# A change to a kernel

A Trainium2 kernel in raw Bass. Each change is traced through the code before it is run; then its result is given, and at the end why.

## The inputs

The reference program's inputs, by name, type and shape:

~~~text
L0_attn_x: float32 [2, 2048, 256]
L0_attn_W1_q: float32 [512, 64]
L0_attn_W2_q: float32 [512, 64]
L0_attn_W1_k: float32 [256, 64]
L0_attn_W2_k: float32 [256, 64]
L0_attn_W_v: float32 [256, 256]
L0_attn_b_v: float32 [256]
L0_attn_W_o: float32 [256, 256]
L0_attn_b_o: float32 [256]
L0_ffn_gate_w: float32 [16, 256]
L0_ffn_gate_b: float32 [16]
L0_ffn_We1: float32 [16, 256, 128]
L0_ffn_be1: float32 [16, 128]
L0_ffn_We2: float32 [16, 128, 256]
L0_ffn_be2: float32 [16, 256]
L0_ffn_We3: float32 [16, 256, 128]
L0_ffn_be3: float32 [16, 128]
L0_ffn_ws1: float32 [256, 256]
L0_ffn_bs1: float32 [256]
L0_ffn_ws2: float32 [256, 256]
L0_ffn_bs2: float32 [256]
L0_ffn_ws3: float32 [256, 256]
L0_ffn_bs3: float32 [256]
~~~

## The kernel

This version passes the check below. Parts that the changes do not touch are left out, as marked.

~~~python
from collections import namedtuple
from contextlib import ExitStack
import concourse.bass as bass
from concourse import mybir
FP32 = mybir.dt.float32
FP16 = mybir.dt.float16
BF16 = mybir.dt.bfloat16
I32 = mybir.dt.int32
ALU = mybir.AluOpType
ACT = mybir.ActivationFunctionType
AX = mybir.AxisListType.X
P = 128
BATCH, T, D = 2, 2048, 256
DC = D // P
TILES = BATCH * T // P
BT = 4
BLOCKS = TILES // BT
BW = BT * P
EPS = 1e-5
E, G, TOPK, INTER = 16, 4, 2, 128
SHARED = 2 * INTER
ROUND = 4
SLOT_TILES = -(-((TOPK * TILES * P + E * (P - 1)) // P) // ROUND) * ROUND
TO_WHOLE = 1.5 * 2.0 ** 23
LOWEST = -3.0e38
H, PL = 16, 6
DH = D // H
HG = 4
GROUPS = H // HG
HR = P // HG
QW = 512
QC = T // QW
KT = T // P
SCALE = 6.0 ** -0.5
def dma_rows(ap):
    return ap.rearrange("(n p) d -> p n d", p=P)
def over_partitions(ap, n, *shape):
    flat = ap.rearrange("(o n) -> o n", o=1) if len(ap.shape) == 1 else ap.rearrange("(o e) i -> o e i", o=1)
    return flat.to_broadcast([n, *shape])
class Core:
    pass
def setup(nc, core, x_dram, ctx):
    sb = lambda name, shape, dt=FP32: ctx.enter_context(nc.sbuf_tensor(name, shape, dt))
    core.x = sb("x_res", [P, TILES, D])
    core.ident = sb("ident", [P, P])
    core.ident16 = sb("ident16", [P, P], FP16)
    core.before = sb("before", [P, P], BF16)
    core.ones = sb("ones", [P, P], BF16)
    core.falling = sb("falling", [P, E])
    core.lower4 = sb("lower4", [P, G, G])
    core.full_tiles = sb("full_tiles", [P, TILES])
    core.tile_id = sb("tile_id", [P, SLOT_TILES])
    core.row_id = sb("row_id", [P, P])
    core.part_id = sb("part_id", [P, 1])
    core.tile_of_pair = sb("tile_of_pair", [P, TILES * TOPK])
    core.banks = ctx.enter_context(nc.psum_tensor("banks", [P, 8, 512], FP32))
    core.bank = [core.banks[:, i, :] for i in range(8)]
    x_loaded = ring_semaphores(nc, "x_loaded", BLOCKS)
    with nc.Block() as block:
        filled = nc.alloc_semaphore(name="filled")
        @block.sync
        def _(sp):
            rows = dma_rows(x_dram.rearrange("b t d -> (b t) d"))
            for b in range(BLOCKS):
                sp.dma_start(core.x[:, b * BT:(b + 1) * BT, :], rows[:, b * BT:(b + 1) * BT, :]).then_inc(x_loaded[b], 16)
        @block.gpsimd
        def _(pool):
            pool.memset(core.ident[:], 0.0)
            pool.memset(core.ident16[:], 0.0)
            pool.memset(core.before[:], 1.0)
            pool.memset(core.ones[:], 1.0)
            pool.memset(core.lower4[:], 1.0).then_inc(filled, 1)
            pool.iota(core.falling[:], [[-1, E]], base=E, channel_multiplier=0, allow_small_or_imprecise_dtypes=True)
            pool.iota(core.full_tiles[:], [[P, TILES]], base=0, channel_multiplier=0, allow_small_or_imprecise_dtypes=True)
            pool.iota(core.row_id[:], [[1, P]], base=0, channel_multiplier=0, allow_small_or_imprecise_dtypes=True)
            pool.iota(core.part_id[:], [[0, 1]], base=0, channel_multiplier=1, allow_small_or_imprecise_dtypes=True)
            pool.iota(core.tile_of_pair[:], [[1, TILES], [0, TOPK]], base=0, channel_multiplier=0, allow_small_or_imprecise_dtypes=True)
            pool.iota(core.tile_id[:], [[1, SLOT_TILES]], base=0, channel_multiplier=0, allow_small_or_imprecise_dtypes=True)
            pool.wait_ge(filled, 1)
            for eye in (core.ident, core.ident16):
                pool.affine_select(out=eye[:], in_=eye[:], compare_op=ALU.not_equal, fill=1.0, base=0,
                                   pattern=[[-1, P]], channel_multiplier=1)
            pool.affine_select(out=core.before[:], in_=core.before[:], compare_op=ALU.is_gt, fill=0.0, base=0,
                               pattern=[[1, P]], channel_multiplier=-1)
            pool.affine_select(out=core.lower4[:], in_=core.lower4[:], compare_op=ALU.is_gt, fill=0.0, base=0,
                               pattern=[[1, G], [-1, G]], channel_multiplier=0)
    return x_loaded
def norm_statistics(nc, dve, act, core, s, sem, x_loaded=None):
    if dve is not None:
        n = [0]
        def step(ins):
            n[0] += 1
            ins.then_inc(sem.stat_step, 1)
            dve.wait_ge(sem.stat_step, n[0])
        def block_statistics(i):
            for j in range(BT):
                dve.bn_stats(s.parts[:, bass.ds(i * BT + j, 1), :], core.x[:, bass.ds(i * BT + j, 1), :]
                             .rearrange("p o d -> p (o d)")).then_inc(sem.stats, 1)
# ... lines 99 to 120 left out
def semaphores(nc, tag, names):
    names = names.split()
    return namedtuple("Semaphores", names)(*[nc.alloc_semaphore(name=f"{tag}_{name}") for name in names])
def ring_semaphores(nc, name, n):
    return [nc.alloc_semaphore(name=f"{name}{k}") for k in range(n)]
def give_back(nc, *kinds):
    nc.clear_and_free_semaphores([one for kind in kinds for one in kind])
    nc.all_engine_barrier()
def block_steps(eng, emit, lag):
    for n in range(4):
        emit(n, n % 2, n // 2)
    with eng.Fori(2, BLOCKS // 2) as i:
        for q in range(2):
            emit(i * 2 + q, q, i)
    for n in range(BLOCKS, BLOCKS + lag):
        emit(n, n % 2, n // 2)
def has_block(n, lag):
    return not isinstance(n, int) or 0 <= n - lag < BLOCKS
def after(n, first):
    return not isinstance(n, int) or n >= first
def ffn(nc, core, w, xn_rows, y_slots, tag, x_loaded=None, out=None):
    ctx = ExitStack()
    with ctx:
        sb = lambda name, shape, dt=FP32: ctx.enter_context(nc.sbuf_tensor(f"{tag}_{name}", shape, dt))
        x, bank = core.x, core.bank
# ... lines 146 to 149 left out
        UP = DC * 2 * INTER + 2
# ... lines 151 to 157 left out
        PAIRS = TILES * TOPK
# ... lines 159 to 168 left out
        def ring(n, width):
            at = taken[0]
            taken[0] += n * width
            return rings[:, at:at + n * width].rearrange("p (n w) -> p n w", n=n)
# ... lines 173 to 190 left out
        sem = semaphores(nc, tag, "half_ready gate_loaded shared_loaded experts_loaded "
                         "stat_step stats var_ready root_ready gate_turned gate_ready staged turned "
                         "xnt0_ready xnt1_ready logits_ready logits_kept logits_turned logits_stored "
                         "route_step shifted exp_ready pairs_ready counted slots_ready hot_ready inverted tokens_ready "
                         "up_ready silu_ready lin_ready prod_ready down_ready z_ready z_added bs2_added "
                         "rows_turned rows_kept up_kept down_kept up_done gated_ready prod_done "
# ... lines 197 to 201 left out
        def tile(buf, t):
            return buf[:, bass.ds(t, 1), :].rearrange("p o d -> p (o d)")
# ... lines 204 to 212 left out
        def runs(n, lag):
            return not isinstance(n, int) or 0 <= n - lag < SLOT_TILES
        @block.sync
        def _(sp):
            sp.dma_start(gate_rows, w["gate_w"]).then_inc(sem.gate_loaded, 16)
            for n, name in enumerate(("bs1", "bs3")):
                sp.dma_start(bs_rows[2 * n:2 * n + 2, :], w[name].rearrange("(c p) -> c p", p=P)).then_inc(sem.gate_loaded, 16)
            for n, name in enumerate(("be1", "be3")):
                sp.dma_start(be_rows[n * E:(n + 1) * E, :], w[name]).then_inc(sem.gate_loaded, 16)
            sp.dma_start(gate_b[:], over_partitions(w["gate_b"], P, E)).then_inc(sem.gate_loaded, 16)
            sp.dma_start(bs2[:], over_partitions(w["bs2"], P, D)).then_inc(sem.gate_loaded, 16)
            sp.dma_start(ws13[:, :, 0:SHARED], w["ws1"].rearrange("(c p) f -> p c f", p=P)).then_inc(sem.shared_loaded, 16)
            sp.dma_start(ws13[:, :, SHARED:], w["ws3"].rearrange("(c p) f -> p c f", p=P)).then_inc(sem.shared_loaded, 16)
            sp.dma_start(ws2[:], w["ws2"].rearrange("(c p) d -> p c d", p=P)).then_inc(sem.shared_loaded, 16)
            def store_block(n, q, r):
                sp.wait_ge(sem.staged, n + 1)
                sp.dma_start(dma_rows(xn_rows)[:, bass.ds(n * BT, BT), :], stage[:, q, :, :]).then_inc(stage_stored[q], 16)
            block_steps(sp, store_block, 0)
            for c in range(DC):
                sp.dma_start(w_all[:, :, 2 * c * INTER:(2 * c + 1) * INTER], w["We1"][:, c * P:(c + 1) * P, :].rearrange("e p i -> p e i")
                             ).then_inc(sem.experts_loaded, 16)
                sp.dma_start(w_all[:, :, (2 * c + 1) * INTER:(2 * c + 2) * INTER], w["We3"][:, c * P:(c + 1) * P, :].rearrange("e p i -> p e i")
                             ).then_inc(sem.experts_loaded, 16)
            sp.dma_start(w_all[:, :, UP:UP + D], w["We2"].rearrange("e i d -> i e d")).then_inc(sem.experts_loaded, 16)
            sp.dma_start(w_all[:, :, UP + D:], over_partitions(w["be2"], P, E, D)).then_inc(sem.experts_loaded, 16)
            def store_rows(n, j, r):
                sp.wait_ge(sem.y_ready, n + 1)
                sp.dma_start(y_slots[bass.ds(n * P, P), :], y_rows[:, j, :]).then_inc(row_stored[j], 16)
            expert_steps(sp, store_rows, 0)
            for stored in row_stored:
                sp.wait_ge(stored, 16 * (SLOT_TILES // ROUND))
            if out is not None:
                rows = dma_rows(out.rearrange("b t d -> (b t) d"))
                for g in range(TILES // 8):
                    sp.wait_ge(sem.combined, 8 * (g + 1))
                    sp.dma_start(rows[:, g * 8:(g + 1) * 8, :], x[:, g * 8:(g + 1) * 8, :]).then_inc(sem.out_stored, 16)
                sp.wait_ge(sem.out_stored, 16 * (TILES // 8))
        TO_COUNTS, TO_TOKENS = 2, 3
        @block.tensor
        def _(pe):
# ... lines 253 to 295 left out
            def shared_up(i):
                for f in range(4):
# ... lines 298 to 305 left out
                    last.then_inc(sem.up_ready, 1)
            def shared_pairs(first, end):
                with pe.Fori(first, end) as k:
                    for q in range(2):
                        shared_up(k * 2 + q)
                        shared_down(k * 2 + q - 1)
# ... lines 312 to 318 left out
            pe.matmul(bank[6][:, :], core.before[:], assigned[:], start=True, stop=True)
            pe.matmul(bank[7][:, :], core.ones[:], assigned[:], start=True, stop=True).then_inc(sem.counted, 1)
            shared_pairs(TO_COUNTS, TO_TOKENS)
            pe.wait_ge(sem.hot_ready, 1)
# ... lines 323 to 330 left out
            def emit(n, j, r):
# ... lines 332 to 350 left out
                if runs(n, 2):
# ... lines 352 to 354 left out
                    if after(n, 4):
                        pe.wait_ge(sem.y_ready, n - 3)
                    pe.matmul(bank[4 + m][:, 0:D], prod_t[:, m, :], w_down[:, at, 0:D], start=True, stop=True).then_inc(sem.y_done, 1)
            expert_steps(pe, emit, 2)
        @block.scalar
        def _(act):
# ... lines 361 to 365 left out
            def gate_step(n, q, r):
                if has_block(n, 0):
                    act.wait_ge(sem.turned, n + 1)
                    act.activation(xnt[:, 0, bass.ds(n * BW, BW)], bank[0][:, :], ACT.Copy).then_inc(sem.xnt0_ready, 1)
                if has_block(n, 1):
                    act.wait_ge(sem.logits_ready, n)
                    if after(n, 2):
                        act.wait_ge(sem.logits_turned, n - 1)
                    act.activation(logits_t, bank[2][0:E, :], ACT.Copy).then_inc(sem.logits_kept, 1)
# ... lines 375 to 402 left out
            def emit(n, j, r):
# ... lines 404 to 413 left out
                if runs(n, 1):
# ... lines 415 to 417 left out
                    if after(n, 3):
                        act.wait_ge(sem.prod_done, n - 2)
                    act.activation(gated[:, m, :], bank[2 + m][:, 0:P], ACT.Silu, bias=w_up[:, at, UP - 2:UP - 1]).then_inc(sem.gated_ready, 1)
            expert_steps(act, emit, 1)
        @block.gpsimd
        def _(pool):
            pool.wait_ge(sem.gate_loaded, 16 * 7)
            pool.tensor_scalar(bs2[:], bs2[:], 0.5, 0.0, ALU.mult, ALU.add).then_inc(sem.half_ready, 1)
            pool.wait_ge(sem.half_ready, 1)
            with pool.Fori(0, BLOCKS) as i:
                pool.wait_ge(sem.staged, i + 1)
                part = x[:, bass.ds(i * BT, BT), :]
                pool.tensor_tensor(part, part, bs2[:].rearrange("p (o d) -> p o d", o=1).to_broadcast([P, BT, D]), ALU.add
                                   ).then_inc(sem.bs2_added, 1)
            def shared_block(i):
                pool.wait_ge(sem.silu_ready, 2 * i + 2)
                pool.wait_ge(sem.lin_ready, 2 * i + 2)
                if after(i, 1):
                    pool.wait_ge(sem.down_ready, 2 * i)
                pool.tensor_tensor(s_prod.rearrange("p c n -> p (c n)"), s_silu[:].rearrange("p c n -> p (c n)"),
                                   s_lin[:].rearrange("p c n -> p (c n)"), ALU.mult).then_inc(sem.prod_ready, 1)
            def shared_out(i):
                for j in range(2):
                    pool.wait_ge(sem.z_ready, 2 * i + j + 1)
                    pair = x[:, bass.ds(i * BT + 2 * j, 2), :].rearrange("p n d -> p (n d)")
                    pool.tensor_tensor(pair, pair, z_half[:, j, :], ALU.add).then_inc(sem.z_added, 1)
            pool.wait_ge(sem.bs2_added, BLOCKS)
            for stored in stage_stored:
                pool.wait_ge(stored, 16 * (BLOCKS // 2))
            shared_block(0)
            shared_block(1)
            shared_out(0)
            with pool.Fori(2, BLOCKS) as i:
                shared_block(i)
                shared_out(i - 1)
            shared_out(BLOCKS - 1)
            pool.wait_ge(sem.tokens_ready, 1)
            for n in range(SLOT_TILES):
                if n >= ROUND:
                    pool.wait_ge(sem.rows_turned, n - ROUND + 1)
                pool.indirect_dma_start(out=rows_in[:, n % ROUND, :], out_offset=None, in_=xn_rows,
                                        in_offset=bass.IndirectOffsetOnAxis(ap=token_of[:, n:n + 1], axis=0)
                                        ).then_inc(row_loaded[n % ROUND], 16)
            for stored in row_stored:
                pool.wait_ge(stored, 16 * (SLOT_TILES // ROUND))
            for t in range(TILES):
                if t >= 8:
                    pool.wait_ge(sem.combined, t - 7)
                for k in range(TOPK):
                    pool.indirect_dma_start(out=back[:, 2 * (t % 8) + k, :], out_offset=None, in_=y_slots,
                                            in_offset=bass.IndirectOffsetOnAxis(ap=slots[:, t, k:k + 1], axis=0)
                                            ).then_inc(fetched[t % 8], 16)
        @block.vector
        def _(dve):
            norm_statistics(nc, dve, None, core, s, sem, x_loaded)
            logits = table[0].rearrange("p (t e) -> p t e", e=E)
            def gate_step(n, q, r):
# ... lines 475 to 483 left out
                if has_block(n, 1):
                    dve.wait_ge(sem.turned, n)
                    dve.tensor_copy(xnt[:, 1, bass.ds((n - 1) * BW, BW)], bank[1][:, :]).then_inc(sem.xnt1_ready, 1)
                if has_block(n, 3):
                    dve.wait_ge(sem.logits_turned, n - 2)
# ... lines 489 to 494 left out
            def step(ins):
                n[0] += 1
                ins.then_inc(sem.route_step, 1)
                dve.wait_ge(sem.route_step, n[0])
            def by_expert(tab):
                return tab.rearrange("p (t e) -> p t e", e=E)
            def by_group(tab):
                return tab.rearrange("p (q m) -> p q m", m=E // G)
            def spread(ap, m):
                return ap.rearrange("p (n o) -> p n o", o=1).to_broadcast([P, ap.shape[1], m])
            def rows(ap, r):
                return ap.rearrange("p (o m) -> p o m", o=1).to_broadcast([P, r, ap.shape[1]])
            top, total = col[:, 0, :], col[:, 1, :]
# ... lines 508 to 512 left out
            step(dve.tensor_reduce(top, logits, AX, ALU.max))
            dve.tensor_tensor(by_expert(probs), logits, spread(top, E), ALU.subtract).then_inc(sem.shifted, 1)
            dve.wait_ge(sem.exp_ready, 1)
            step(dve.tensor_reduce(total, by_expert(probs), AX, ALU.add))
# ... lines 517 to 536 left out
            for k, pick in ((0, first), (1, second)):
# ... lines 538 to 542 left out
                if k == 0:
                    step(dve.scalar_tensor_tensor(score, first, LOWEST, score, ALU.mult, ALU.add))
            dve.tensor_tensor(assigned[:], first, second, ALU.add).then_inc(sem.pairs_ready, 1)
            for k, pick in ((0, first), (1, second)):
                step(dve.tensor_tensor(work, pick, probs, ALU.mult))
# ... lines 548 to 556 left out
            step(dve.tensor_tensor(ahead, ahead, per_tile, ALU.subtract))
            step(dve.tensor_tensor(expert_major(work), spread(count, TILES), rows(core.full_tiles[:], E), ALU.is_gt))
            step(dve.tensor_reduce(tiles_of, expert_major(work), AX, ALU.add))
            step(dve.tensor_tensor_scan(tiles_end, core.ones[:, 0:1].to_broadcast([P, E]), tiles_of, 0.0, ALU.mult, ALU.add))
# ... lines 561 to 563 left out
            step(dve.tensor_tensor(offset, bank[6][:, :], offset, ALU.add))
            for k, pick in ((0, first), (1, second)):
                step(dve.tensor_tensor(work, pick, offset, ALU.mult))
                step(dve.tensor_reduce(slots_f[:, k::TOPK], by_expert(work), AX, ALU.add))
# ... lines 568 to 589 left out
            def emit(n, j, r):
                if runs(n, 0):
                    expert = dve.value_load(expert_of[0:1, bass.ds(n, 1)], min_val=0, max_val=E - 1)
                    if after(n, ROUND):
                        dve.wait_ge(sem.y_ready, n - ROUND + 1)
                    dve.tensor_copy(w_down[:, j, :], w_all[:, bass.ds(expert, 1), UP:].rearrange("p o f -> p (o f)")).then_inc(sem.down_kept, 1)
                if runs(n, 2):
                    at, m = (j - 2) % ROUND, (j - 2) % 2
                    dve.wait_ge(sem.y_done, n - 1)
                    dve.wait_ge(sem.down_kept, n - 1)
                    if after(n, ROUND + 2):
                        dve.wait_ge(row_stored[at], 16 * (r if j >= 2 else r - 1))
                    dve.tensor_tensor(y_rows[:, at, :], bank[4 + m][:, 0:D], w_down[:, at, D:], ALU.add).then_inc(sem.y_ready, 1)
                if runs(n, 1):
                    at, m = (j - 1) % ROUND, (j - 1) % 2
                    dve.wait_ge(sem.gated_ready, n)
                    if after(n, 3):
                        dve.wait_ge(sem.y_done, n - 2)
                    dve.scalar_tensor_tensor(prod_t[:, m, :], bank[2 + m][:, P:2 * P], w_up[:, at, UP - 1:UP], gated[:, m, :], ALU.add, ALU.mult
                                             ).then_inc(sem.prod_done, 1)
            expert_steps(dve, emit, 2)
            dve.wait_ge(sem.z_added, 2 * BLOCKS)
            added = [0]
            def combine(t, i):
                xt = tile(x, t)
                dve.wait_ge(fetched[added[0] % 8], 32 * (i + 1))
                dve.scalar_tensor_tensor(xt, back[:, 2 * (added[0] % 8), :], weight[:, 0, bass.ds(t, 1)], xt, ALU.mult, ALU.add
                                         ).then_inc(sem.first_added, 1)
                dve.wait_ge(sem.first_added, t + 1)
                dve.scalar_tensor_tensor(xt, back[:, 2 * (added[0] % 8) + 1, :], weight[:, 1, bass.ds(t, 1)], xt, ALU.mult, ALU.add
                                         ).then_inc(sem.combined, 1)
                added[0] += 1
# ... lines 622 to 625 left out
def attention(nc, core, w, tag):
    q_dram = nc.dram_tensor(f"{tag}_q", (BLOCKS, GROUPS, P, BW), FP16, kind="Internal").ap()
    k_dram = nc.dram_tensor(f"{tag}_k", (BLOCKS, GROUPS, P, BW), FP16, kind="Internal").ap()
    v_dram = nc.dram_tensor(f"{tag}_v", (BLOCKS, GROUPS, BT, P, P), FP32, kind="Internal").ap()
    lines(nc, core, w, f"{tag}_lines", q_dram, k_dram, v_dram)
    attend(nc, core, w, f"{tag}_attend", q_dram, k_dram, v_dram)
def lines(nc, core, w, tag, q_dram, k_dram, v_dram):
    ctx = ExitStack()
    with ctx:
        sb = lambda name, shape, dt=FP32: ctx.enter_context(nc.sbuf_tensor(f"{tag}_{name}", shape, dt))
        x, bank = core.x, core.bank
# ... lines 637 to 640 left out
        w_prev = sb("w_prev", [P, DC, P])
        w_o, b_o = sb("w_o", [P, DC, D]), sb("b_o", [P, D])
        b_v, b_v_wide = sb("b_v", [P, DC]), sb("b_v_wide", [P, DC, P])
        goes_on = sb("goes_on", [P, BLOCKS])
# ... lines 645 to 649 left out
        feats = sb("feats", [P, 2, BT * H, HR], FP16)
        q_out, k_out = sb("q_out", [P, GROUPS, BW], FP16), sb("k_out", [P, GROUPS, BW], FP16)
        v_out = sb("v_out", [P, 2, BT, H, HR])
        sem = semaphores(nc, tag, "weights_loaded stat_step stats var_ready root_ready filled b_wide b_projected b_ready "
# ... lines 654 to 657 left out
        WEIGHTS = 16 * 10
        @block.sync
        def _(sp):
            heads = [(w["W1_q"], 0), (w["W2_q"], 64), (w["W1_k"], 128), (w["W2_k"], 192), (w["W_v"], 256)]
            for weight, at in heads:
                n = weight.shape[1]
                sp.dma_start(w_now[:, :, at:at + n], weight[0:D, :].rearrange("(c p) n -> p c n", p=P)).then_inc(sem.weights_loaded, 16)
            for weight, at in heads[0:2]:
                sp.dma_start(w_prev[:, :, at:at + 64], weight[D:2 * D, :].rearrange("(c p) n -> p c n", p=P)).then_inc(sem.weights_loaded, 16)
            sp.dma_start(w_o[:], w["W_o"].rearrange("(c p) n -> p c n", p=P)).then_inc(sem.weights_loaded, 16)
            sp.dma_start(b_v[:], w["b_v"].rearrange("(c p) -> p c", p=P), allow_slow_non_contiguous=True).then_inc(sem.weights_loaded, 16)
            sp.dma_start(b_o[:], over_partitions(w["b_o"], P, D)).then_inc(sem.weights_loaded, 16)
            def step(n, q, r):
                if has_block(n, 2):
                    sp.wait_ge(sem.q_ready, 2 * (n - 1))
                    sp.sem_inc(sem.store_turn, 1)
                    sp.dma_start(q_dram[bass.ds(n - 2, 1), :, :, :].rearrange("o g p n -> p (o g) n"), q_out[:]).then_inc(sem.q_stored, 16)
                    sp.wait_ge(sem.k_ready, 2 * (n - 1))
                    sp.sem_inc(sem.store_turn, 1)
                    sp.dma_start(k_dram[bass.ds(n - 2, 1), :, :, :].rearrange("o g p n -> p (o g) n"), k_out[:]).then_inc(sem.k_stored, 16)
                if has_block(n, 0):
                    sp.wait_ge(sem.value_ready, BT * n + BT)
                    for j in range(BT):
                        sp.dma_start(v_dram[bass.ds(n, 1), :, j, :, :].rearrange("o g p n -> p (o g) n"),
                                     v_out[:, q, j, :, :].rearrange("p (g h) r -> p g (h r)", g=GROUPS)).then_inc(v_stored[q], 16)
            block_steps(sp, step, 2)
            for stored in v_stored:
                sp.wait_ge(stored, 16 * BT * BLOCKS // 2)
            sp.wait_ge(sem.q_stored, 16 * BLOCKS)
            sp.wait_ge(sem.k_stored, 16 * BLOCKS)
        @block.gpsimd
        def _(pool):
            pool.memset(feats[:], 0.0)
            pool.memset(xt[:], 0.0)
            pool.memset(v_out[:], 1.0)
            pool.memset(goes_on[:], 1.0).then_inc(sem.filled, 1)
            pool.wait_ge(sem.filled, 1)
            pool.memset(goes_on[:, 0:BLOCKS:BLOCKS // BATCH], 0.0).then_inc(sem.filled, 1)
            pool.wait_ge(sem.b_ready, 1)
            def step(n, q, r):
                if has_block(n, 0):
                    pool.wait_ge(sem.staged, n + 1)
                    part = x[:, bass.ds(n * BT, BT), :]
                    pool.tensor_tensor(part, part, b_o[:].rearrange("p (o d) -> p o d", o=1).to_broadcast([P, BT, D]), ALU.add
                                       ).then_inc(sem.bo_added, 1)
                if has_block(n, 1):
                    pool.wait_ge(sem.points_ready, BT * n)
                    if after(n, 2):
                        pool.wait_ge(sem.squared, n - 1)
                    p1, p2 = points[:, 1 - q, :, 0, :, :], points[:, 1 - q, :, 1, :, :]
                    o = other[:].rearrange("p (a h) c -> p a h c", h=H)
                    spread = lambda ap, m: ap.to_broadcast([P, 2 * BT, H, m])
                    pool.tensor_tensor(o[:, :, :, 0:3], p1[:, :, :, 1:4], spread(p2[:, :, :, 0:1], 3), ALU.mult)
                    pool.tensor_tensor(o[:, :, :, 3:5], p1[:, :, :, 2:4], spread(p2[:, :, :, 1:2], 2), ALU.mult)
                    pool.tensor_tensor(o[:, :, :, 5:6], p1[:, :, :, 3:4], p2[:, :, :, 2:3], ALU.mult).then_inc(sem.other_ready, 1)
            block_steps(pool, step, 1)
        @block.tensor
        def _(pe):
            pe.wait_ge(sem.weights_loaded, WEIGHTS)
            pe.wait_ge(sem.b_wide, 1)
            for c in range(DC):
                last = pe.matmul(bank[2][:, 0:D], b_v_wide[:, c, :], w_o[:, c, :], start=(c == 0), stop=(c == DC - 1))
            last.then_inc(sem.b_projected, 1)
            pe.wait_ge(sem.filled, 2)
            pe.wait_ge(sem.b_ready, 1)
            def step(n, q, r):
                if has_block(n, 0):
                    pe.wait_ge(sem.staged, n + 1)
                    if after(n, 1):
                        pe.wait_ge(sem.xt_ready, 2 * n)
                    for c in range(DC):
                        for j in range(BT):
                            last = pe.transpose(bank[c][:, j * P:(j + 1) * P], stage[:, q, j, c * P:(c + 1) * P], core.ident[:])
                    last.then_inc(sem.turned, 1)
                if has_block(n, 2):
                    pe.wait_ge(sem.feats_ready, n - 1)
                    for side, first, signal in ((0, 6, sem.q_turned), (1, 4, sem.k_turned)):
                        if side == 0 and after(n, 3):
                            pe.wait_ge(sem.q_ready, 2 * (n - 2))
                        if side == 1:
                            pe.wait_ge(sem.value_ready, BT * (min(n, BLOCKS) if isinstance(n, int) else n))
                            if after(n, 3):
                                pe.wait_ge(sem.k_ready, 2 * (n - 2))
                        for g in range(GROUPS):
                            turned = bank[first + g // 2].bitcast(FP16)
                            for j in range(BT):
                                at = (g % 2) * BW + j * P
                                last = pe.transpose(turned[:, at:at + P],
                                                    feats[:, side, j * H + g * HG:j * H + (g + 1) * HG, :].rearrange("p h r -> p (h r)"),
                                                    core.ident16[:])
                            if g % 2:
                                last.then_inc(signal, 1)
                if has_block(n, 0):
                    pe.wait_ge(sem.xt_ready, 2 * n + 2)
                    for j in range(BT):
                        if after(n, 1):
                            pe.wait_ge(sem.value_ready, BT * (n - 1) + j + 1)
                        if j >= 2 and after(n, 2):
                            pe.wait_ge(sem.k_ready, 2 * (n - 2) + j - 1)
                        now = lambda c: xt[:, c, 1 + j * P:1 + (j + 1) * P]
                        pe.matmul(bank[2 + j], now(0), w_now[:, 0, :], start=True, stop=False)
                        for c in range(DC):
                            pe.matmul(bank[2 + j][:, 0:P], xt[:, c, j * P:(j + 1) * P], w_prev[:, c, :], start=False, stop=False)
                        pe.matmul(bank[2 + j], now(1), w_now[:, 1, :], start=False, stop=True).then_inc(sem.projected, 1)
            block_steps(pe, step, 2)
        @block.scalar
        def _(act):
            norm_statistics(nc, None, act, core, s, sem)
            act.wait_ge(sem.filled, 2)
            def step(n, q, r):
                if has_block(n, 0):
                    act.wait_ge(sem.turned, n + 1)
                    act.activation(xt[:, :, 0:1], xt[:, :, BW:BW + 1], ACT.Copy, scale=goes_on[:, bass.ds(n, 1)]).then_inc(sem.edge_ready, 1)
                    act.wait_ge(sem.edge_ready, n + 1)
                    for c in range(DC):
                        act.activation(xt[:, c, 1:], bank[c], ACT.Copy).then_inc(sem.xt_ready, 1)
                if has_block(n, 2):
                    for buf, first, turned, stored, signal in ((q_out, 6, sem.q_turned, sem.q_stored, sem.q_ready),
                                                               (k_out, 4, sem.k_turned, sem.k_stored, sem.k_ready)):
                        if after(n, 3):
                            act.wait_ge(stored, 16 * (n - 2))
                        for g in range(2):
                            act.wait_ge(turned, 2 * (n - 2) + g + 1)
                            act.activation(buf[:, 2 * g:2 * g + 2, :].rearrange("p g n -> p (g n)"), bank[first + g].bitcast(FP16), ACT.Copy
                                           ).then_inc(signal, 1)
                if has_block(n, 1):
                    act.wait_ge(sem.squared, n)
                    act.activation(size[:], size[:], ACT.Sqrt).then_inc(sem.size_ready, 1)
                if has_block(n, 0):
                    if after(n, 2):
                        act.wait_ge(sem.other_ready, n - 1)
                        act.wait_ge(sem.squared, n - 1)
                        act.wait_ge(v_stored[q], 16 * BT * r)
                    for j in range(BT):
                        act.wait_ge(sem.projected, BT * n + j + 1)
                        act.activation(points[:, q, j:2 * BT:BT, :, :, :].rearrange("p a b h c -> p a (b h c)"),
                                       bank[2 + j][:, 0:2 * P].rearrange("p (a n) -> p a n", a=2), ACT.Copy).then_inc(sem.points_ready, 1)
                        act.activation(v_out[:, q, j, :, 0:DH], bank[2 + j][:, 2 * P:].rearrange("p (h d) -> p h d", h=H), ACT.Copy
                                       ).then_inc(sem.value_ready, 1)
            block_steps(act, step, 2)
        STEPS = 9
        @block.vector
        def _(dve):
            dve.wait_ge(sem.weights_loaded, WEIGHTS)
            dve.tensor_copy(b_v_wide[:], b_v[:].rearrange("p (c o) -> p c o", o=1).to_broadcast([P, DC, P])).then_inc(sem.b_wide, 1)
            norm_statistics(nc, dve, None, core, s, sem)
            dve.wait_ge(sem.b_projected, 1)
            dve.tensor_tensor(b_o[:], bank[2][:, 0:D], b_o[:], ALU.add).then_inc(sem.b_ready, 1)
            dve.wait_ge(sem.filled, 2)
            def step_block(n, q, r):
                if has_block(n, 0):
                    if after(n, 2):
                        dve.wait_ge(sem.turned, n - 1)
                    for j in range(BT):
                        t = n * BT + j
                        last = dve.tensor_scalar(stage[:, q, j, :], x[:, bass.ds(t, 1), :].rearrange("p o d -> p (o d)"),
                                                 s.mean[:, bass.ds(t, 1)], s.rstd[:, bass.ds(t, 1)], ALU.subtract, ALU.mult)
                    last.then_inc(sem.staged, 1)
                if has_block(n, 1):
                    make_lines(n, 1 - q)
            def make_lines(n, ring):
                done = [0]
                def step(ins):
                    done[0] += 1
                    ins.then_inc(sem.line_step, 1)
                    dve.wait_ge(sem.line_step, (n - 1) * STEPS + done[0])
                dve.wait_ge(sem.points_ready, BT * n)
                if after(n, 2):
                    dve.wait_ge(sem.feats_ready, n - 1)
                p1, p2 = points[:, ring, :, 0, :, :], points[:, ring, :, 1, :, :]
                o = line[:].rearrange("p (a h) c -> p a h c", h=H)
                spread = lambda ap, m: ap.to_broadcast([P, 2 * BT, H, m])
                dve.tensor_tensor(o[:, :, :, 0:3], spread(p1[:, :, :, 0:1], 3), p2[:, :, :, 1:4], ALU.mult)
                dve.tensor_tensor(o[:, :, :, 3:5], spread(p1[:, :, :, 1:2], 2), p2[:, :, :, 2:4], ALU.mult)
                step(dve.tensor_tensor(o[:, :, :, 5:6], p1[:, :, :, 2:3], p2[:, :, :, 3:4], ALU.mult))
                dve.wait_ge(sem.other_ready, n)
                step(dve.tensor_tensor(line[:], line[:], other[:], ALU.subtract))
                step(dve.tensor_tensor(other[:], line[:], line[:], ALU.mult))
                dve.tensor_reduce(size[:], other[:], AX, ALU.add).then_inc(sem.squared, 1)
                dve.wait_ge(sem.size_ready, n)
                step(dve.tensor_scalar(size[:], size[:], 1e-12, None, ALU.max))
                step(dve.reciprocal(inverse[:], size[:]))
                step(dve.tensor_tensor(line[:], line[:], inverse[:].rearrange("p (n o) -> p n o", o=1)
                                       .to_broadcast([P, 2 * BT * H, PL]), ALU.mult))
                lq, lk = line[:, 0:BT * H, :], line[:, BT * H:, :]
                step(dve.tensor_scalar(lk[:, :, 1:5:3], lk[:, :, 1:5:3], -1.0, None, ALU.mult))
                if after(n, 2):
                    dve.wait_ge(sem.k_turned, 2 * (n - 1))
                twice = lambda ap: ap.rearrange("p n (o c) -> p n o c", o=1).to_broadcast([P, BT * H, 2, PL])
                lk = lk[:, :, ::-1]
                q_high = feats[:, 0, :, 0:2 * PL].rearrange("p n (a c) -> p n a c", a=2)
                q_low = feats[:, 0, :, 2 * PL:4 * PL].rearrange("p n (a c) -> p n a c", a=2)
                k_both = feats[:, 1, :, 0:4 * PL].rearrange("p n (a c) -> p n a c", a=2)
                k_high, k_low = k_both[:, :, :, 0:PL], k_both[:, :, :, PL:]
                step(dve.tensor_copy(q_high, twice(lq)))
                step(dve.tensor_copy(k_high, twice(lk)))
                dve.tensor_tensor(q_low, twice(lq), q_high, ALU.subtract)
                dve.tensor_tensor(k_low, twice(lk), k_high, ALU.subtract).then_inc(sem.feats_ready, 1)
                assert done[0] == STEPS
            block_steps(dve, step_block, 1)
    give_back(nc, sem, v_stored)
def attend(nc, core, w, tag, q_dram, k_dram, v_dram):
    ctx = ExitStack()
    with ctx:
        sb = lambda name, shape, dt=FP32: ctx.enter_context(nc.sbuf_tensor(f"{tag}_{name}", shape, dt))
        x, banks = core.x, core.banks
        SLOTS, RING, LAG = 3, 4, 2
        ALL = BATCH * GROUPS
        q_now = sb("q_now", [P, HG, T], FP16)
        k_now = sb("k_now", [P, T], FP16)
        v_now = sb("v_now", [P, KT, P])
        probs = sb("probs", [P, RING, HG, QW])
        w_o = sb("w_o", [P, GROUPS, D])
        sums, below = sb("sums", [P, QW]), sb("below", [P, QW])
        heads = sb("heads", [P, 2, QW])
        score = [banks[:, 2 * n:2 * n + 2, :] for n in range(SLOTS)]
        out_bank, proj_bank = banks[:, 6, :], banks[:, 7, :]
        sem = semaphores(nc, tag, "zeroed w_loaded mask_turn shuffle_turn load_turn scores_ready exp_done masked pv_done sums_kept chain_step heads_ready "
                    "proj_done proj_added")
        q_loaded, kv_loaded = ring_semaphores(nc, f"{tag}_q_loaded", QC), ring_semaphores(nc, f"{tag}_kv_loaded", QC)
        block = ctx.enter_context(nc.Block())
        per_chunk = QW // P
        units = [(qc, kt, max(0, kt - per_chunk * qc) * P) for qc in range(QC) for kt in range(per_chunk * (qc + 1))]
        U = len(units)
        last_of = [max(u for u, v in enumerate(units) if v[0] == qc) for qc in range(QC)]
        diagonal = [u for u, (qc, kt, _) in enumerate(units) if kt >= per_chunk * qc]
        project_at = {10: (3, 0), 11: (3, 1), 12: (0, 0), 13: (0, 1), 21: (1, 0), 22: (1, 1), 33: (2, 0), 34: (2, 1)}
        turn = {3: 0, 0: 1, 1: 2, 2: 3}
        def projected_before(g, qc, half):
            return 2 * (QC * g - 1 + turn[qc]) + half
        def batch_of(g):
            return g // GROUPS
        def groups(eng, emit, end=None):
            emit(0)
            with eng.Fori(1, end or ALL) as g:
                emit(g)
        def later(g):
            return not isinstance(g, int) or g > 0
        @block.sync
        def _(sp):
            sp.wait_ge(sem.zeroed, 1)
            for j in range(HG):
                sp.dma_start(w_o[j * HR:j * HR + DH, :, :], w["W_o"].rearrange("(g j d) n -> j d g n", j=HG, d=DH)[j]
                             ).then_inc(sem.w_loaded, 16)
            def load_q(g, m):
                i, gr = batch_of(g) * QC + m, g % GROUPS
                for j in range(HG):
                    rows = slice(j * HR, (j + 1) * HR)
                    sp.dma_start(q_now[rows, j, m * QW:(m + 1) * QW],
                                 q_dram[bass.ds(i, 1), bass.ds(gr, 1), rows, :].rearrange("o g p n -> p (o g n)")).then_inc(q_loaded[m], 16)
            def load_kv(g, m):
                i, gr = batch_of(g) * QC + m, g % GROUPS
                sp.dma_start(k_now[:, m * QW:(m + 1) * QW],
                             k_dram[bass.ds(i, 1), bass.ds(gr, 1), :, :].rearrange("o g p n -> p (o g n)")).then_inc(kv_loaded[m], 16)
                sp.dma_start(v_now[:, m * BT:(m + 1) * BT, :],
                             v_dram[bass.ds(i, 1), bass.ds(gr, 1), :, :, :].rearrange("o g t p n -> p (o g t) n")).then_inc(kv_loaded[m], 16)
            for m in range(QC):
                load_q(0, m)
                load_kv(0, m)
            with sp.Fori(0, ALL - 1) as g:
                for m in range(QC - 1):
                    sp.wait_ge(sem.scores_ready, 2 * (U * g + last_of[m] + 1))
                    sp.sem_inc(sem.load_turn, 1)
                    load_q(g + 1, m)
                for m in range(QC):
                    sp.wait_ge(sem.pv_done, U * g + last_of[QC - 2] + 1 + (m + 1) * BT)
                    sp.sem_inc(sem.load_turn, 1)
                    load_kv(g + 1, m)
                load_q(g + 1, QC - 1)
        @block.tensor
        def _(pe):
            def half_scores(g, u, half):
                qc, kt, c0 = units[u]
                hu = 2 * u + half
                if u == 0 or units[u - 1][0] != qc:
                    if half == 0:
                        pe.wait_ge(q_loaded[qc], 16 * HG * (g + 1))
                        pe.wait_ge(kv_loaded[qc], 32 * (g + 1))
                older = hu - SLOTS if hu >= SLOTS else max(h for h in range(-SLOTS, 0) if (h + 2 * U) % SLOTS == hu % SLOTS)
                if later(g) or older >= 0:
                    pe.wait_ge(sem.exp_done, 2 * U * g + older + 1)
                for j in range(2):
                    h = 2 * half + j
                    last = pe.matmul(score[hu % SLOTS][:, j, c0:QW], k_now[:, kt * P:(kt + 1) * P],
                                     q_now[:, h, qc * QW + c0:(qc + 1) * QW], start=True, stop=True)
                last.then_inc(sem.scores_ready, 1)
            def weigh(g, u):
                qc, kt, c0 = units[u]
                pe.wait_ge(sem.exp_done, 2 * (U * g + u + 1))
                if u in diagonal:
                    pe.wait_ge(sem.masked, len(diagonal) * g + diagonal.index(u) + 1)
                if kt == 0 and (later(g) or qc > 0):
                    pe.wait_ge(sem.sums_kept, QC * g + qc)
                for h in range(HG):
                    rows = slice(h * HR, (h + 1) * HR)
                    last = pe.matmul(out_bank[rows, c0:QW], v_now[:, kt, rows], probs[:, u % RING, h, c0:QW],
                                     start=(kt == 0), stop=(u == last_of[qc]))
                last.then_inc(sem.pv_done, 1)
            def project(g, qc, half):
                mine = g - 1 if qc == QC - 1 else g
                pe.wait_ge(sem.heads_ready, QC * mine + qc + 1)
                before = projected_before(g, qc, half)
                if later(before):
                    pe.wait_ge(sem.proj_added, before)
                for j in range(2):
                    at = (2 * half + j) * P
                    last = pe.matmul(proj_bank[:, j * D:(j + 1) * D], heads[:, qc % 2, at:at + P],
                                     w_o[:, bass.ds(mine % GROUPS, 1), :].rearrange("p o d -> p (o d)"), start=True, stop=True)
                last.then_inc(sem.proj_done, 1)
            def step(g, u):
                half_scores(g, u, 0)
                half_scores(g, u, 1)
                if u >= LAG:
                    weigh(g, u - LAG)
                elif later(g):
                    weigh(g - 1, U + u - LAG)
                if u in project_at:
                    qc, half = project_at[u]
                    if qc < QC - 1 or later(g):
                        project(g, qc, half)
            def group(g):
                for u in range(U):
                    step(g, u)
            pe.wait_ge(sem.w_loaded, 16 * HG)
            groups(pe, group)
            for u in range(U - LAG, U):
                weigh(ALL - 1, u)
            for half in range(2):
                project(ALL, QC - 1, half)
        @block.scalar
        def _(act):
            def group(g):
                for u, (qc, kt, c0) in enumerate(units):
                    for half in range(2):
                        hu = 2 * u + half
                        act.wait_ge(sem.scores_ready, 2 * U * g + hu + 1)
                        if half == 0 and (later(g) or u >= RING):
                            act.wait_ge(sem.pv_done, U * g + u - RING + 1)
                        act.activation(probs[:, u % RING, 2 * half:2 * half + 2, c0:QW], score[hu % SLOTS][:, :, c0:QW], ACT.Exp,
                                       scale=SCALE).then_inc(sem.exp_done, 1)
            groups(act, group)
        @block.gpsimd
        def _(pool):
            pool.memset(q_now[:], 0.0)
            pool.memset(w_o[:], 0.0).then_inc(sem.zeroed, 1)
            def group(g):
                for u in diagonal:
                    c0 = units[u][2]
                    pool.wait_ge(sem.exp_done, 2 * (U * g + u + 1))
                    pool.sem_inc(sem.mask_turn, 1)
                    part = probs[:, u % RING, :, c0:c0 + P]
                    pool.affine_select(out=part, in_=part, compare_op=ALU.is_ge, fill=0.0, base=0,
                                       pattern=[[0, HG], [1, P]], channel_multiplier=-1).then_inc(sem.masked, 1)
            groups(pool, group)
        @block.vector
        def _(dve):
            def chunk(g, qc):
                dve.wait_ge(sem.pv_done, U * g + last_of[qc] + 1)
                if later(g) or qc > 0:
                    dve.wait_ge(sem.heads_ready, QC * g + qc)
                dve.tensor_copy(sums[:], out_bank).then_inc(sem.sums_kept, 1)
                dve.wait_ge(sem.sums_kept, QC * g + qc + 1)
                dve.sem_inc(sem.shuffle_turn, 1)
                dve.stream_shuffle(below[:], sums[:], [DH] * HR).then_inc(sem.chain_step, 1)
                dve.wait_ge(sem.chain_step, 2 * (QC * g + qc) + 1)
                dve.reciprocal(below[:], below[:]).then_inc(sem.chain_step, 1)
                dve.wait_ge(sem.chain_step, 2 * (QC * g + qc) + 2)
                dve.tensor_tensor(heads[:, qc % 2, :], sums[:], below[:], ALU.mult).then_inc(sem.heads_ready, 1)
            def add(g, qc):
                mine = g - 1 if qc == QC - 1 else g
                for half in range(2):
                    dve.wait_ge(sem.proj_done, projected_before(g, qc, half) + 1)
                    t = batch_of(mine) * KT + qc * BT + 2 * half
                    pair = x[:, bass.ds(t, 2), :].rearrange("p n d -> p (n d)")
                    dve.tensor_tensor(pair, proj_bank, pair, ALU.add).then_inc(sem.proj_added, 1)
            def group(g):
                chunk(g, 0)
                if later(g):
                    add(g, QC - 1)
                add(g, 0)
                for qc in range(1, QC - 1):
                    chunk(g, qc)
                    add(g, qc)
                chunk(g, QC - 1)
            groups(dve, group)
            add(ALL, QC - 1)
    give_back(nc, sem, q_loaded, kv_loaded)
FFN_NAMES = "gate_w gate_b We1 be1 We2 be2 We3 be3 ws1 bs1 ws2 bs2 ws3 bs3"
ATTN_NAMES = "W1_q W2_q W1_k W2_k W_v b_v W_o b_o"
def macaron(nc, d, out):
    w = {n: d[f"L0_ffn_{n}"] for n in FFN_NAMES.split()}
    a = {n: d[f"L0_attn_{n}"] for n in ATTN_NAMES.split()}
    xn_rows = nc.dram_tensor("xn_rows", (BATCH * T, D), FP32, kind="Internal").ap()
    y_slots = nc.dram_tensor("y_slots", (SLOT_TILES * P, D), FP32, kind="Internal").ap()
    core = Core()
    with ExitStack() as ctx:
        x_loaded = setup(nc, core, d["L0_attn_x"], ctx)
        ffn(nc, core, w, xn_rows, y_slots, "f1", x_loaded=x_loaded)
        attention(nc, core, a, "attn")
        ffn(nc, core, w, xn_rows, y_slots, "f2", out=out)
def kernel(**inputs):
    import numpy as np
    import concourse.bacc as bacc
    from concourse.bass_utils import run_bass_kernel_spmd
    nc = bacc.Bacc("TRN2", target_bir_lowering=False, num_devices=1)
    arrays, d = {}, {}
    for name, value in inputs.items():
        a = np.ascontiguousarray(value)
        arrays[name] = a
        d[name] = nc.dram_tensor(name, a.shape, mybir.dt.from_np(a.dtype), kind="ExternalInput").ap()
    out = nc.dram_tensor("out", (BATCH, T, D), FP32, kind="ExternalOutput").ap()
    macaron(nc, d, out)
    return run_bass_kernel_spmd(nc, [arrays], core_ids=[0]).results[0]["out"]
~~~

## The check

Each version is built for the chip and then run in the instruction-level simulator with its race detector on. The run must end, and the outputs must be finite and agree with the reference within bounds. A version can fail by a data race, a semaphore race, a deadlock, NaN or inf, wrong values, a read of memory that it has not written, or a refusal by the build. The simulator fills memory that was never written with NaN and refuses most reads of bytes that still belong to an earlier tile.

## Change 1, to the kernel above

~~~diff
--- before.py
+++ after.py
@@ -813,8 +813,8 @@
                         last = dve.tensor_scalar(stage[:, q, j, :], x[:, bass.ds(t, 1), :].rearrange("p o d -> p (o d)"),
                                                  s.mean[:, bass.ds(t, 1)], s.rstd[:, bass.ds(t, 1)], ALU.subtract, ALU.mult)
                     last.then_inc(sem.staged, 1)
-                if has_block(n, 1):
-                    make_lines(n, 1 - q)
+                if has_block(n, 2):
+                    make_lines(n - 1, q)
             def make_lines(n, ring):
                 done = [0]
                 def step(ins):
@@ -854,7 +854,7 @@
                 dve.tensor_tensor(q_low, twice(lq), q_high, ALU.subtract)
                 dve.tensor_tensor(k_low, twice(lk), k_high, ALU.subtract).then_inc(sem.feats_ready, 1)
                 assert done[0] == STEPS
-            block_steps(dve, step_block, 1)
+            block_steps(dve, step_block, 2)
     give_back(nc, sem, v_stored)
 def attend(nc, core, w, tag, q_dram, k_dram, v_dram):
     ctx = ExitStack()
@@ -881,10 +881,10 @@
         U = len(units)
         last_of = [max(u for u, v in enumerate(units) if v[0] == qc) for qc in range(QC)]
         diagonal = [u for u, (qc, kt, _) in enumerate(units) if kt >= per_chunk * qc]
-        project_at = {10: (3, 0), 11: (3, 1), 12: (0, 0), 13: (0, 1), 21: (1, 0), 22: (1, 1), 33: (2, 0), 34: (2, 1)}
+        project_at = {first + j: (qc, j) for qc, first in ((QC - 1, 7), (0, 11), (1, 19), (2, 31)) for j in range(BT)}
         turn = {3: 0, 0: 1, 1: 2, 2: 3}
-        def projected_before(g, qc, half):
-            return 2 * (QC * g - 1 + turn[qc]) + half
+        def projected_before(g, qc, j):
+            return BT * (QC * g - 1 + turn[qc]) + j
         def batch_of(g):
             return g // GROUPS
         def groups(eng, emit, end=None):
@@ -941,49 +941,51 @@
                     last = pe.matmul(score[hu % SLOTS][:, j, c0:QW], k_now[:, kt * P:(kt + 1) * P],
                                      q_now[:, h, qc * QW + c0:(qc + 1) * QW], start=True, stop=True)
                 last.then_inc(sem.scores_ready, 1)
-            def weigh(g, u):
+            def weigh(g, u, half):
                 qc, kt, c0 = units[u]
-                pe.wait_ge(sem.exp_done, 2 * (U * g + u + 1))
-                if u in diagonal:
-                    pe.wait_ge(sem.masked, len(diagonal) * g + diagonal.index(u) + 1)
-                if kt == 0 and (later(g) or qc > 0):
-                    pe.wait_ge(sem.sums_kept, QC * g + qc)
+                if half == 0:
+                    pe.wait_ge(sem.exp_done, 2 * (U * g + u + 1))
+                    if u in diagonal:
+                        pe.wait_ge(sem.masked, len(diagonal) * g + diagonal.index(u) + 1)
+                    if kt == 0 and (later(g) or qc > 0):
+                        pe.wait_ge(sem.sums_kept, QC * g + qc)
+                middle = (c0 + QW) // 2
+                cols = slice(c0, middle) if half == 0 else slice(middle, QW)
                 for h in range(HG):
                     rows = slice(h * HR, (h + 1) * HR)
-                    last = pe.matmul(out_bank[rows, c0:QW], v_now[:, kt, rows], probs[:, u % RING, h, c0:QW],
-                                     start=(kt == 0), stop=(u == last_of[qc]))
-                last.then_inc(sem.pv_done, 1)
-            def project(g, qc, half):
+                    last = pe.matmul(out_bank[rows, cols], v_now[:, kt, rows], probs[:, u % RING, h, cols],
+                                     start=(kt == 0 and half == 0), stop=(u == last_of[qc] and half == 1))
+                if half == 1:
+                    last.then_inc(sem.pv_done, 1)
+            def project(g, qc, j):
                 mine = g - 1 if qc == QC - 1 else g
                 pe.wait_ge(sem.heads_ready, QC * mine + qc + 1)
-                before = projected_before(g, qc, half)
-                if later(before):
-                    pe.wait_ge(sem.proj_added, before)
-                for j in range(2):
-                    at = (2 * half + j) * P
-                    last = pe.matmul(proj_bank[:, j * D:(j + 1) * D], heads[:, qc % 2, at:at + P],
-                                     w_o[:, bass.ds(mine % GROUPS, 1), :].rearrange("p o d -> p (o d)"), start=True, stop=True)
-                last.then_inc(sem.proj_done, 1)
+                before = projected_before(g, qc, j)
+                if later(before - 1):
+                    pe.wait_ge(sem.proj_added, before - 1)
+                pe.matmul(proj_bank[:, j % 2 * D:(j % 2 + 1) * D], heads[:, qc % 2, j * P:(j + 1) * P],
+                          w_o[:, bass.ds(mine % GROUPS, 1), :].rearrange("p o d -> p (o d)"), start=True, stop=True).then_inc(sem.proj_done, 1)
             def step(g, u):
-                half_scores(g, u, 0)
-                half_scores(g, u, 1)
-                if u >= LAG:
-                    weigh(g, u - LAG)
-                elif later(g):
-                    weigh(g - 1, U + u - LAG)
+                for half in range(2):
+                    half_scores(g, u, half)
+                    if u >= LAG:
+                        weigh(g, u - LAG, half)
+                    elif later(g):
+                        weigh(g - 1, U + u - LAG, half)
                 if u in project_at:
-                    qc, half = project_at[u]
+                    qc, j = project_at[u]
                     if qc < QC - 1 or later(g):
-                        project(g, qc, half)
+                        project(g, qc, j)
             def group(g):
                 for u in range(U):
                     step(g, u)
             pe.wait_ge(sem.w_loaded, 16 * HG)
             groups(pe, group)
             for u in range(U - LAG, U):
-                weigh(ALL - 1, u)
-            for half in range(2):
-                project(ALL, QC - 1, half)
+                for half in range(2):
+                    weigh(ALL - 1, u, half)
+            for j in range(BT):
+                project(ALL, QC - 1, j)
         @block.scalar
         def _(act):
             def group(g):
@@ -1025,11 +1027,10 @@
                 dve.tensor_tensor(heads[:, qc % 2, :], sums[:], below[:], ALU.mult).then_inc(sem.heads_ready, 1)
             def add(g, qc):
                 mine = g - 1 if qc == QC - 1 else g
-                for half in range(2):
-                    dve.wait_ge(sem.proj_done, projected_before(g, qc, half) + 1)
-                    t = batch_of(mine) * KT + qc * BT + 2 * half
-                    pair = x[:, bass.ds(t, 2), :].rearrange("p n d -> p (n d)")
-                    dve.tensor_tensor(pair, proj_bank, pair, ALU.add).then_inc(sem.proj_added, 1)
+                for j in range(BT):
+                    dve.wait_ge(sem.proj_done, projected_before(g, qc, j) + 1)
+                    rows = x[:, bass.ds(batch_of(mine) * KT + qc * BT + j, 1), :].rearrange("p n d -> p (n d)")
+                    dve.tensor_tensor(rows, proj_bank[:, j % 2 * D:(j % 2 + 1) * D], rows, ALU.add).then_inc(sem.proj_added, 1)
             def group(g):
                 chunk(g, 0)
                 if later(g):
~~~

### Trace

1. The hunks in order.
   - `step_block`: `make_lines(n, 1 - q)` under `has_block(n, 1)` becomes `make_lines(n - 1, q)` under `has_block(n, 2)`. It touches `points`, `line`, `other`, `size`, `feats` and their semaphores.
   - `block_steps(dve, step_block, 2)`: one more tail step.
   - `project_at`, `projected_before`: four pieces per chunk, starting at units 7, 11, 19 and 31.
   - `weigh`: split into two column halves of bank 6; `pv_done` is raised on half 1.
   - `project`: one piece, half of bank 7; it waits for `before - 1` on `proj_added`.
   - `step` and the PE tail: `weigh` is called by halves, which in `step` interleave with score halves.
   - `add`: four adds, each from half of bank 7.

2. Lines, indices. BLOCKS = 32 / 4 = 8. At step n the call handles block b = n - 2, with parameter b + 1 and ring q = n % 2 = b % 2. The first call is n = 2 (parameter 1, block 0, ring 0); a middle one is n = 5 (block 3, ring 1); the last is n = 9 (block 7, ring 1). `line_step` waits at `(n - 1) * STEPS + done[0]`, with base 0 for block 0 and 63 for block 7. Every count keeps its meaning.

3. Lines, does the extra lag make a cycle? ACT step n waits `squared >= n`, which is block n-1, now made in DVE step n+1. That DVE step first needs `turned >= n` (PE step n-1), then `points_ready >= 4n` (ACT step n-1) and `other_ready >= n` (pool step n, which itself needs `squared >= n-1`, from DVE step n). DVE then waits for `size_ready` from ACT step n, whose earlier waits include `turned >= n+1` and q/k turns of block n-2. PE makes those in step n after `feats_ready >= n-1`, which is DVE step n. PE's `value_ready` wait of 4n there is ACT step n-1, whose own `squared >= n-1` is also DVE step n. No cycle appears. At the tail, ACT step 8 waits `squared >= 8`, supplied by DVE step 9; that step's `k_turned >= 14` comes from PE step 8, fed by DVE step 8. Closed.

4. Lines, is `points` overwritten early? ACT writes block n into ring q after `other_ready >= n-1` and `squared >= n-1`, covering both readers of block n-2. `feats` is rewritten after `k_turned >= 2b`, and the q turns precede the k turns on PE. `stage` is rewritten after `turned >= n-1`. Closed by those waits.

5. Attend, units. T = 2048 and QW = 512 give chunks of 4, 8, 12 and 16 units, so U = 40: qc0 is 0 to 3, qc1 4 to 11, qc2 12 to 23, qc3 24 to 39. `last_of` is 3, 11, 23, 39. With LAG = 2, `weigh` of unit v runs in step v + 2.

6. `weigh` halves. At kt = 0, c0 is 0, so half 0 covers columns 0:256 with `start=True` and half 1 covers 256:512 with `start=False`. Does half 1 add onto stale sums? The Trainium skill's PSUM page says that a first matmul clears the written bits over the whole 2 KiB bank on the quadrants written, and a later one overwrites where the bit is clear. Each head owns one 32-row quadrant, so half 1 overwrites. The `sums_kept` wait at half 0 precedes both. `pv_done` rises after half 1, and PE matmuls complete in program order, so it covers half 0. Values are sound.

7. Do the interleaved halves stall against ACT? Before `half_scores(u, 1)` PE now waits for `exp_done` of unit u-2. ACT's exp of unit u-2 needs `pv_done` of unit u-6, raised in step u-4. No cycle there.

8. `project` counts. For g = 0, qc0: `before` = 4 * (0 - 1 + 1) + j = j. Pieces 0 and 1 do not wait; piece 2 waits for 1 and piece 3 for 2. For g = 1, qc3, j = 0: `before` = 4 * 3 = 12, matching the 12 pieces of group 0, and the wait is for 11. Piece k therefore waits until piece k-2 has been added, which protects the half bank that it rewrites.

9. What orders piece k against the read of piece k-1? They use different 256-column halves of the same bank 7. Piece 1 is issued in step 12 with no wait on `proj_added`, while DVE's `add` may be reading piece 0. The exp and `heads_ready` waits in between do not depend on that add. The Trainium skill's PSUM page counts a TensorE write and a VectorE read in one bank and quadrant at once as a collision, even at disjoint columns. So an unordered bank pair exists. Whether the two overlap depends on timing: a step of matmuls separates successive pieces.

10. Placement of projections against DVE order. DVE's `group` runs `chunk(g, 0)`, then `add(g, QC - 1)` if later, then `add(g, 0)`, and only then `chunk(g, 1)`. `add(g, 0)` now waits four times on `proj_done`; for g = 0 the values are 1, 2, 3, 4. The fourth comes from `project(0, 0, 3)`, placed at unit 11 + 3 = 14.

11. Can PE reach that projection? Step 14 for g = 0 runs `half_scores(0, 14, 0)`, then `weigh(0, 12, 0)`. Unit 12 is (qc 2, kt 0), so the line `pe.wait_ge(sem.sums_kept, QC * g + qc)` asks for 2. The first `sums_kept` comes from `chunk(0, 0)`, the second only from `chunk(0, 1)`, which DVE reaches after the fourth `proj_done`. `project` stands at the end of step 14, after both weigh halves. PE waits for DVE's `chunk(0, 1)`; DVE waits for PE's `project(0, 0, 3)`. This is a cycle on every schedule. The old table had both qc0 projections at 12 and 13, before this wait.

12. The other placements. qc3 pieces at 7 to 10 come after `weigh` of unit 4 (step 6), which needs only `chunk(g, 0)`. qc1 pieces at 19 to 22 precede the unit 24 wait in step 26. qc2 pieces at 31 to 34 precede step 2 of the next group. Only the qc0 run crosses its boundary. `heads` rings are protected, since DVE's adds wait for every piece before the buffer is rewritten.

13. Weighing. The `lines` change holds by its waits. In `attend` the bank 7 sharing is a possible conflict, open from step 12, and could be reported first by a detector that orders by bank. The step 14 cycle is certain in the first group, whatever the timing. The forecast is a hang, with the bank conflict as the alternative.

Verdict before the run: it deadlocks (chance of passing: 2 in 100).

### Result

The version failed with a data race.

~~~text
PsumBankConflict: PSUM bank conflict (core 0): PE WRITE(banks) and the earlier DVE READ(banks) both use PSUM bank 7, partitions 0-31, and nothing orders them: the earlier instruction is DVE instruction #649 and engine PE is only synchronized with DVE instructions through #648.
Prior Instruction I-7174 : DVE TensorTensor wait:S[attn_attend_proj_done]>=1 out=[dt.float32@x_res_set:[[8192, 128], [1, 256]]] in=[dt.float32@banks_set+3584:[[4096, 128], [1, 256]], dt.float32@x_res_set:[[8192, 128], [1, 256]]] op=AluOpType.add  update:S[attn_attend_proj_added]++1
Current Instruction I-4750 :  PE Matmult wait:S[attn_attend_heads_ready]>=1 out=[dt.float32@banks_set+3840:[[4096, 128], [1, 256]]] in=[dt.float32@attn_attend_w_o_set:[[1024, 128], [1, 256]], dt.float32@attn_attend_heads_set+128:[[1024, 128], [1, 128]]] start_tensor_calc=True stop_tensor_calc=True tile_size=(128, 128) tile_position=(0, 0)  update:S[attn_attend_proj_done]++1
~~~

## Trying a fix

Step 9 found it: DVE #649, which adds piece 0, reads bank 7 while the matmul of piece 1 writes at +3840, waiting only for `heads_ready`. The repair tried here waits for `proj_added >= before`, as no bank is spare. Step 11's cycle also stands; moving both colliding runs one unit earlier cures it.

~~~diff
--- before.py
+++ after.py
@@ -882,5 +882,5 @@
         last_of = [max(u for u, v in enumerate(units) if v[0] == qc) for qc in range(QC)]
         diagonal = [u for u, (qc, kt, _) in enumerate(units) if kt >= per_chunk * qc]
-        project_at = {first + j: (qc, j) for qc, first in ((QC - 1, 7), (0, 11), (1, 19), (2, 31)) for j in range(BT)}
+        project_at = {first + j: (qc, j) for qc, first in ((QC - 1, 6), (0, 10), (1, 19), (2, 31)) for j in range(BT)}
         turn = {3: 0, 0: 1, 1: 2, 2: 3}
         def projected_before(g, qc, j):
@@ -962,6 +962,6 @@
                 pe.wait_ge(sem.heads_ready, QC * mine + qc + 1)
                 before = projected_before(g, qc, j)
-                if later(before - 1):
-                    pe.wait_ge(sem.proj_added, before - 1)
+                if later(before):
+                    pe.wait_ge(sem.proj_added, before)
                 pe.matmul(proj_bank[:, j % 2 * D:(j % 2 + 1) * D], heads[:, qc % 2, j * P:(j + 1) * P],
                           w_o[:, bass.ds(mine % GROUPS, 1), :].rearrange("p o d -> p (o d)"), start=True, stop=True).then_inc(sem.proj_done, 1)
~~~

Each piece now follows the previous add, so PE and DVE alternate on bank 7. The qc0 pieces end in step 13, before unit 12 asks for `sums_kept`; qc3 pieces occupy 6 to 9, after step 5 has released `chunk(g, 0)`, so no key collides. The new waits name adds that DVE reaches without a later PE step. The remaining risk is a fault in the halved `weigh` or after it, which the stop hid; a pass is likely. Chance of passing: 89 in 100.

The patched version passed the check.

The pass confirms that bank 7 is ordered and that every wait in the run is met. The patched version was not run on a chip. The wait for `before` cures the conflict; it gives up the overlap of one half's matmul with the other half's add, an overlap that the bank rule forbids. Of the two runs that were moved, only the qc0 run stood in step 11's cycle; the qc3 run moves to free unit 10 for it. Neither hunk was tested alone, so the earlier placement against step 11's cycle rests on the code.

## Why change 1 failed

The rule comes from the Trainium skill's PSUM page: a TensorE write and a VectorE read must be ordered by bank and quadrant. Before the change, `project` waited for all earlier adds and `add` read the whole bank after its matmuls. A chip can be harmed: by that page, overlapping accesses raise `PSUM_COLLISION`, and reads mostly return wrong data. No chip run is shown.

The trace in hindsight. Step 9 found the exact pair, but step 13 ranked it below the cycle: "The step 14 cycle is certain in the first group". Step 9's "Whether the two overlap depends on timing" is true of the accesses themselves, but step 13 let it make the pair only "a possible conflict" and an alternative to the hang. The detector asks only whether something orders the two. Nothing does on any schedule: piece 0 is issued in step 11 and piece 1 in step 12. Both accesses can occur before the stall in step 14, so the unordered pair is met first.

Step 11's cycle holds by the printed code, but the failing run stopped before it, so no run shows it. The patched version does not have it, since its qc0 pieces stand at 10 to 13. Step 8's "protects the half bank that it rewrites" is true of the bytes, but the bank is the unit to protect.

To carry over. When two of TensorE, ScalarE and VectorE use one PSUM bank, check that the waits order every pair of accesses that share a quadrant of it, even at disjoint columns. When ranking faults, count a pair that nothing orders as certain to be reported by this check once both accesses are reached, and place it by the step in which the later one is issued.
